# A hand-synchronised raw Bass kernel for the whole decoder layer: LoRA attention, gated long convolution, top-4 expert FFN and three post-layernorms

A Trainium2 kernel in raw Bass, reviewed for correctness before it was run.

## The reference

~~~python
import numpy as np
import jax
import jax.numpy as jnp
def _softmax(x, axis=-1):
    return jax.nn.softmax(x, axis=axis)
def _gelu(x):
    return jax.nn.gelu(x, approximate=True)
def _silu(x):
    return jax.nn.silu(x)
def _sigmoid(x):
    return jax.nn.sigmoid(x)
def _layernorm(x, axis=-1, eps=1e-05):
    m = jnp.mean(x, axis=axis, keepdims=True)
    v = jnp.var(x, axis=axis, keepdims=True)
    return (x - m) / jnp.sqrt(v + eps)
def _scatter_add(tgt, idx, src, axis=0):
    return tgt.at[idx].add(src)
def _segment_sum(src, seg, n):
    return jax.ops.segment_sum(src, seg, n)
kernel_name = 'mk_decoder_postln_d1_seqx_r8_ccca5e'
def setup_inputs(seed: int=0):
    np.random.seed(seed)
    _w = jnp.asarray
    def _rec_inputs():
        import jax
        import jax.numpy as jnp
        _rk = jax.random.key(seed)
        x = -0.0002928 + 1 * jax.random.normal(jax.random.fold_in(_rk, 1), (8, 128, 256), jnp.float32)
        _lenS = 128 - jax.random.randint(jax.random.fold_in(_rk, 7), (8,), 0, max(1, 128 // 4) + 1, jnp.int32)
        _lenS2 = 128 - jax.random.randint(jax.random.fold_in(_rk, 8), (8,), 0, max(1, 128 // 4) + 1, jnp.int32)
        fside_S2_0 = -0.00337071 + 1.01897 * jax.random.normal(jax.random.fold_in(_rk, 11), (128,), jnp.float32)
        _ctx_2048P = jax.random.normal(jax.random.fold_in(_rk, 12), (8, 16, 256), jnp.float32)
        _ctx_2048c = jax.random.dirichlet(jax.random.fold_in(_rk, 512), 0.3 * jnp.ones((16,), jnp.float32), (8, 128))
        _ctx_2048t = jnp.einsum('bsk,bkd->bsd', _ctx_2048c, _ctx_2048P)
        _ctx_2048t = _ctx_2048t * jax.lax.rsqrt(jnp.mean(jnp.square(_ctx_2048t)) + 1e-12) * 0.953939
        ctx_2048 = 0.000675642 + 1.00031 * (_ctx_2048t + 0.3 * jax.random.normal(jax.random.fold_in(_rk, 612), (8, 128, 256), jnp.float32))
        return (x, fside_S2_0, ctx_2048)
    x, fside_S2_0, ctx_2048 = _rec_inputs()
    def _L0_attn_setup():
        import jax, jax.numpy as jnp
        import numpy as np
        DIM = 256
        HEADS = 16
        HEAD_DIM = DIM // HEADS
        RANK = 16
        ALPHA = 8.0
        SCALING = ALPHA / RANK
        SCALE = HEAD_DIM ** (-0.5)
        def lora_linear(x, W, b, Bm, Am):
            out = jnp.einsum('bld,od->blo', x, W) + b
            upd = jnp.einsum('blr,or->blo', jnp.einsum('bld,rd->blr', x, Bm), Am)
            return out + SCALING * upd
        def _split(t):
            B, L, D = t.shape
            return t.reshape(B, L, HEADS, HEAD_DIM).transpose(0, 2, 1, 3)
        key = jax.random.key(seed)
        ks = jax.random.split(key, 20)
        B, L = (4, 256)
        x = jax.random.normal(ks[0], (B, L, DIM), dtype=jnp.float32)
        s = 0.02
        inp = {'x': x}
        for i, name in enumerate(['q', 'k', 'v', 'o']):
            inp[f'W{name}'] = jax.random.normal(ks[1 + 4 * i], (DIM, DIM), jnp.float32) * s
            inp[f'b{name}'] = jax.random.normal(ks[2 + 4 * i], (DIM,), jnp.float32) * s
            inp[f'B{name}'] = jax.random.normal(ks[3 + 4 * i], (RANK, DIM), jnp.float32) * s
            inp[f'A{name}'] = jax.random.uniform(ks[4 + 4 * i], (DIM, RANK), jnp.float32, -0.1, 0.1)
        return inp
    _L0_attn_all = _L0_attn_setup()
    _L0_attn_in = {k: v for k, v in _L0_attn_all.items() if k in ('Wq', 'bq', 'Bq', 'Aq', 'Wk', 'bk', 'Bk', 'Ak', 'Wv', 'bv', 'Bv', 'Av', 'Wo', 'bo', 'Bo', 'Ao')}
    del _L0_attn_all
    def _L0_xattn_setup():
        import jax, jax.numpy as jnp
        import numpy as np
        key = jax.random.key(seed)
        ks = jax.random.split(key, 5)
        B, D, L, NH = (2, 128, 256, 8)
        H = D // NH
        return {'v': jax.random.normal(ks[0], (B, D, L), jnp.float32), 'k': jax.random.normal(ks[1], (H, L), jnp.float32) * 0.1, 'bias': jax.random.normal(ks[2], (D,), jnp.float32), 'x1': jax.random.normal(ks[3], (B, D, L), jnp.float32), 'x2': jax.random.normal(ks[4], (B, D, L), jnp.float32), 'num_heads': NH}
    _L0_xattn_all = _L0_xattn_setup()
    _L0_xattn_in = {k: v for k, v in _L0_xattn_all.items() if k in ('k',)}
    del _L0_xattn_all
    def _L0_ffn_setup():
        import jax, jax.numpy as jnp
        import numpy as np
        TOP_K = 4
        key = jax.random.key(seed)
        k1, k2, k3, k4 = jax.random.split(key, 4)
        B, S, D, E, H, O = (4, 256, 256, 8, 128, 256)
        scale = 0.02
        return {'x': jax.random.normal(k1, (B, S, D), dtype=jnp.float32), 'wg': jax.random.normal(k2, (D, E), dtype=jnp.float32) * scale, 'w1': jax.random.normal(k3, (E, H, D), dtype=jnp.float32) * scale, 'w2': jax.random.normal(k4, (E, O, H), dtype=jnp.float32) * scale}
    _L0_ffn_all = _L0_ffn_setup()
    _L0_ffn_in = {k: v for k, v in _L0_ffn_all.items() if k in ('wg', 'w1', 'w2')}
    del _L0_ffn_all
    return {'x': x, 'fside_S2_0': fside_S2_0, 'ctx_2048': ctx_2048, 'L0_attn_Wq': _L0_attn_in['Wq'], 'L0_attn_bq': _L0_attn_in['bq'], 'L0_attn_Bq': _L0_attn_in['Bq'], 'L0_attn_Aq': _L0_attn_in['Aq'], 'L0_attn_Wk': _L0_attn_in['Wk'], 'L0_attn_bk': _L0_attn_in['bk'], 'L0_attn_Bk': _L0_attn_in['Bk'], 'L0_attn_Ak': _L0_attn_in['Ak'], 'L0_attn_Wv': _L0_attn_in['Wv'], 'L0_attn_bv': _L0_attn_in['bv'], 'L0_attn_Bv': _L0_attn_in['Bv'], 'L0_attn_Av': _L0_attn_in['Av'], 'L0_attn_Wo': _L0_attn_in['Wo'], 'L0_attn_bo': _L0_attn_in['bo'], 'L0_attn_Bo': _L0_attn_in['Bo'], 'L0_attn_Ao': _L0_attn_in['Ao'], 'L0_xattn_k': _L0_xattn_in['k'], 'L0_ffn_wg': _L0_ffn_in['wg'], 'L0_ffn_w1': _L0_ffn_in['w1'], 'L0_ffn_w2': _L0_ffn_in['w2']}
def reference(x, fside_S2_0, ctx_2048, L0_attn_Wq, L0_attn_bq, L0_attn_Bq, L0_attn_Aq, L0_attn_Wk, L0_attn_bk, L0_attn_Bk, L0_attn_Ak, L0_attn_Wv, L0_attn_bv, L0_attn_Bv, L0_attn_Av, L0_attn_Wo, L0_attn_bo, L0_attn_Bo, L0_attn_Ao, L0_xattn_k, L0_ffn_wg, L0_ffn_w1, L0_ffn_w2):
    import jax
    import jax.numpy as jnp
    def _L0_attn_ref(x, Wq, bq, Bq, Aq, Wk, bk, Bk, Ak, Wv, bv, Bv, Av, Wo, bo, Bo, Ao):
        import jax, jax.numpy as jnp
        import numpy as np
        DIM = 256
        HEADS = 16
        HEAD_DIM = DIM // HEADS
        RANK = 16
        ALPHA = 8.0
        SCALING = ALPHA / RANK
        SCALE = HEAD_DIM ** (-0.5)
        def lora_linear(x, W, b, Bm, Am):
            out = jnp.einsum('bld,od->blo', x, W) + b
            upd = jnp.einsum('blr,or->blo', jnp.einsum('bld,rd->blr', x, Bm), Am)
            return out + SCALING * upd
        def _split(t):
            B, L, D = t.shape
            return t.reshape(B, L, HEADS, HEAD_DIM).transpose(0, 2, 1, 3)
        q = _split(lora_linear(x, Wq, bq, Bq, Aq))
        k = _split(lora_linear(x, Wk, bk, Bk, Ak))
        v = _split(lora_linear(x, Wv, bv, Bv, Av))
        scores = jnp.einsum('bhqd,bhkd->bhqk', q, k) * SCALE
        attn = jax.nn.softmax(scores, axis=-1)
        out = jnp.einsum('bhqk,bhkd->bhqd', attn, v)
        B, H, L, hd = out.shape
        out = out.transpose(0, 2, 1, 3).reshape(B, L, H * hd)
        return lora_linear(out, Wo, bo, Bo, Ao)
    def _L0_xattn_ref(v, k, bias, x1, x2, num_heads):
        import jax, jax.numpy as jnp
        import numpy as np
        B, D, L = v.shape
        H = D // num_heads
        fft_size = 2 * L
        vr = v.reshape(B, H, num_heads, L)
        x1r = x1.reshape(B, H, num_heads, L)
        x2r = x2.reshape(B, H, num_heads, L)
        kv = vr[:, :, :, None, :] * x2r[:, :, None, :, :]
        k_f = jnp.fft.rfft(k.astype(jnp.float32), n=fft_size)
        y = jnp.fft.irfft(jnp.fft.rfft(kv, n=fft_size) * k_f[None, :, None, None, :], n=fft_size)[..., :L]
        skip = bias.astype(jnp.float32).reshape(H, num_heads)[None, :, :, None, None]
        y = y + kv * skip
        out = jnp.einsum('bhijl,bhil->bhjl', y, x1r)
        return out.reshape(B, D, L)
    def _L0_ffn_ref(x, wg, w1, w2):
        import jax, jax.numpy as jnp
        import numpy as np
        TOP_K = 4
        B, S, D = x.shape
        xt = x.reshape(B * S, D)
        gate = xt @ wg
        top_val, top_idx = jax.lax.top_k(gate, TOP_K)
        gs = jax.nn.softmax(top_val, axis=-1)
        gs_eff = jnp.ones_like(gs) + gs - jax.lax.stop_gradient(gs)
        h = jax.nn.relu(jnp.einsum('nd,ehd->neh', xt, w1))
        out_all = jnp.einsum('neh,eoh->neo', h, w2)
        out_k = jnp.take_along_axis(out_all, top_idx[:, :, None], axis=1)
        out = jnp.einsum('nk,nko->no', gs_eff, out_k)
        return out.reshape(B, S, -1)
    x = _layernorm(x + _L0_attn_ref(x, L0_attn_Wq, L0_attn_bq, L0_attn_Bq, L0_attn_Aq, L0_attn_Wk, L0_attn_bk, L0_attn_Bk, L0_attn_Ak, L0_attn_Wv, L0_attn_bv, L0_attn_Bv, L0_attn_Av, L0_attn_Wo, L0_attn_bo, L0_attn_Bo, L0_attn_Ao), axis=-1)
    x = _layernorm(x + _L0_xattn_ref(x, L0_xattn_k, fside_S2_0, ctx_2048, ctx_2048, 8), axis=-1)
    x = _layernorm(x + _L0_ffn_ref(x, L0_ffn_wg, L0_ffn_w1, L0_ffn_w2), axis=-1)
    return x
_drawn_inputs = setup_inputs
def setup_inputs(seed=0):
    import zlib
    import numpy as np
    out = dict(_drawn_inputs(seed))
    spreads = {}
    factors = {'L0_attn_Wq': 8.0,
     'L0_attn_bq': 8.0,
     'L0_attn_Bq': 8.0,
     'L0_attn_Aq': 8.0,
     'L0_attn_Wk': 8.0,
     'L0_attn_bk': 64.0,
     'L0_attn_Bk': 8.0,
     'L0_attn_Ak': 8.0,
     'L0_attn_Wv': 3.843,
     'L0_attn_bv': 5.07,
     'L0_attn_Bv': 8.0,
     'L0_attn_Av': 8.0,
     'L0_attn_Wo': 3.286,
     'L0_attn_Bo': 8.0,
     'L0_attn_Ao': 8.0,
     'L0_attn_bo': 8.0}
    for name, (base, spread) in spreads.items():
        noise = np.random.default_rng([zlib.crc32(name.encode()), seed]).standard_normal(out[name].shape)
        drawn = base * np.exp(spread * noise) if base else spread * noise
        out[name] = jnp.asarray(drawn.astype(out[name].dtype))
    for name, factor in factors.items():
        out[name] = (out[name] * factor).astype(out[name].dtype)
    return out
~~~

## The kernel

A first version; none has passed the check yet.

The kernel runs the whole layer on one core with five engine programs joined by counting semaphores. LoRA updates are first folded into the projection weights. Attention is then software-pipelined over the eight batch entries in groups of four heads, with masked keys and zero-padded values so that full-width matmuls serve 16-wide heads. The causal convolution becomes three Toeplitz matmuls per head, and the skip term a block-ones matmul. The top-4 routing is a rank computation, and expert outputs are accumulated straight into the residual.

~~~python
from contextlib import ExitStack
import concourse.bass as bass
from concourse import mybir
F32 = mybir.dt.float32
I32 = mybir.dt.int32
ALU = mybir.AluOpType
ACT = mybir.ActivationFunctionType
AX = mybir.AxisListType
B = 8
S = 128
D = 256
C = D // 128
HEADS, HD = 16, 16
GROUPS = 4
GH = HEADS // GROUPS
RANK = 16
LORA = 8.0 / RANK
SCALE = HD ** -0.5
NH = 16
CH = S // NH
E, TOP, HID = 8, 4, 128
EPS = 1e-5
NEWTON = 3
NEWTON_OPS = 4 + 3 * NEWTON
MATS = 4
Q, K, V, O = range(MATS)
TOEP_SLOTS = 4
IDENT, BLOCK, HMASK, TRI, CONSTS = 0, 128, 256, 264, 328
def program(nc, x, xT, ctx_rows, ctx_cols, WT, loraB, loraA, bqk, bvo, skip_bias, toep, w1T, w2T, wgT, consts, out):
    with ExitStack() as stack:
        def sb(name, shape, dt=F32):
            return stack.enter_context(nc.sbuf_tensor(name, shape, dt))
        def sem(name):
            return stack.enter_context(nc.semaphore(name))
        x_sb = sb("x_sb", [S, B, D])
        xT_sb = sb("xT_sb", [128, 2, C, S])
        ctx_r = sb("ctx_r", [S, B, D])
        ctx_c = sb("ctx_c", [128, C, B, S])
        w_sb = sb("w_sb", [128, MATS, C, D])
        loraB_sb = sb("loraB_sb", [RANK, MATS, D])
        loraA_sb = sb("loraA_sb", [RANK, MATS, D])
        bqk_sb = sb("bqk_sb", [128, 2, C])
        bvo_sb = sb("bvo_sb", [128, 2, D])
        skip_sb = sb("skip_sb", [128, 1])
        toep_sb = sb("toep_sb", [128, TOEP_SLOTS, 2, 128])
        w1_sb = sb("w1_sb", [128, C, E * HID])
        w2_sb = sb("w2_sb", [HID, E, D])
        wg_sb = sb("wg_sb", [128, C, E])
        const_sb = sb("const_sb", [128, CONSTS])
        ident = const_sb[:, IDENT:IDENT + 128]
        block_ones = const_sb[:, BLOCK:BLOCK + 128]
        head_mask = const_sb[:, HMASK:HMASK + 8].rearrange("p (e w) -> p e w", e=2)
        earlier = const_sb[:, TRI:TRI + E * E]
        qT = sb("qT", [128, 2, C, S])
        kT = sb("kT", [128, 2, C, S])
        kM = sb("kM", [128, 2, C, 2, GH, S])
        vz = sb("vz", [S, 2, C, 2, GH, 2 * HD])
        rowmax = sb("rowmax", [S, 2, GH])
        shifted = sb("shifted", [S, 2, GH * S])
        probs = sb("probs", [S, 2, GH * S])
        probsT = sb("probsT", [S, 2, GH * S])
        ones = sb("ones", [128, 2, 2 * HD])
        inv_sum = sb("inv_sum", [128, C, S])
        attnT = sb("attnT", [128, C, S])
        x1 = sb("x1", [S, B, D])
        x2 = sb("x2", [S, B, D])
        stats = sb("stats", [S, B, 6])
        moments = sb("moments", [S, B, 2])
        nw_v = sb("nw_v", [S, B])
        nw_h = sb("nw_h", [S, B])
        nw_a = sb("nw_a", [S, B])
        rstd = sb("rstd", [S, B])
        vT = sb("vT", [128, C, B, S])
        gated = sb("gated", [S, B, D])
        direct = sb("direct", [S, B, D])
        kv = sb("kv", [128, 2, C, B * CH * CH])
        z = sb("z", [128, 2, C, B * CH * CH])
        mixT = sb("mixT", [128, C, B, S])
        x2T = sb("x2T", [128, C, B * S])
        gateT = sb("gateT", [E, B * S])
        gate = sb("gate", [S, B, E])
        above = sb("above", [S, B, E * E])
        ties = sb("ties", [S, B, E * E])
        rank = sb("rank", [S, B, E])
        chosen = sb("chosen", [S, B, E])
        top = sb("top", [S, B])
        soft = sb("soft", [S, B, E])
        total = sb("total", [S, B])
        weight = sb("weight", [S, B, E])
        hT = sb("hT", [HID, 2, 2 * S])
        final = sb("final", [S, B, D])
        bank = [stack.enter_context(nc.psum_tensor(f"bank{i}", [128, 512], F32)) for i in range(8)]
        ps_scores, ps_turned = bank[0:2], bank[2:4]
        ps_attn, ps_qk, ps_v, ps_o = bank[4], bank[5], bank[6], bank[7]
        ld_w, ld_lora, ld_small, ld_const = sem("ld_w"), sem("ld_lora"), sem("ld_small"), sem("ld_const")
        ld_x, ld_ctx, ld_ffn = sem("ld_x"), sem("ld_ctx"), sem("ld_ffn")
        ld_xT = [sem("ld_xT0"), sem("ld_xT1")]
        ld_toep = [sem(f"ld_toep{i}") for i in range(TOEP_SLOTS)]
        stored = sem("stored")
        lora_done, w_ready, cleared, xb_ready = sem("lora_done"), sem("w_ready"), sem("cleared"), sem("xb_ready")
        qk_done, v_done, qk_ready, v_ready, kM_ready = (
            sem("qk_done"), sem("v_done"), sem("qk_ready"), sem("v_ready"), sem("kM_ready"))
        scores_done, max_ready, shifted_ready, probs_ready, turned_done, probsT_ready = (
            sem("scores_done"), sem("max_ready"), sem("shifted_ready"), sem("probs_ready"), sem("turned_done"),
            sem("probsT_ready"))
        pv_done, inv_ready, attnT_ready, o_done = sem("pv_done"), sem("inv_ready"), sem("attnT_ready"), sem("o_done")
        x1_summed, x1_stats, x1_moments, x1_ready = (
            sem("x1_summed"), sem("x1_stats"), sem("x1_moments"), sem("x1_ready"))
        newton = sem("newton")
        vT_done, vT_ready, gated_ready, blocks_done, direct_ready, base_ready = (
            sem("vT_done"), sem("vT_ready"), sem("gated_ready"), sem("blocks_done"), sem("direct_ready"),
            sem("base_ready"))
        kv_ready, conv_done, z_ready, mixT_ready = sem("kv_ready"), sem("conv_done"), sem("z_ready"), sem("mixT_ready")
        mix_done, x2_summed, x2_stats, x2_moments, x2_ready = (
            sem("mix_done"), sem("x2_summed"), sem("x2_stats"), sem("x2_moments"), sem("x2_ready"))
        x2T_done, x2T_ready, gateT_done, gateT_ready, gate_done, gating, gate_exp = (
            sem("x2T_done"), sem("x2T_ready"), sem("gateT_done"), sem("gateT_ready"), sem("gate_done"),
            sem("gating"), sem("gate_exp"))
        h_done, h_ready, expert_done, combined = sem("h_done"), sem("h_ready"), sem("expert_done"), sem("combined")
        x3_stats, x3_moments, final_ready = sem("x3_stats"), sem("x3_moments"), sem("final_ready")
        block = stack.enter_context(nc.Block())
        @block.sync
        def _(sp):
            sp.dma_start(loraB_sb[:], loraB).then_inc(ld_lora, 16)
            sp.dma_start(loraA_sb[:], loraA).then_inc(ld_lora, 16)
            sp.dma_start(w_sb[:], WT).then_inc(ld_w, 16)
            sp.dma_start(xT_sb[:, 0], xT[0]).then_inc(ld_xT[0], 16)
            sp.dma_start(const_sb[:], consts).then_inc(ld_const, 16)
            sp.dma_start(xT_sb[:, 1], xT[1]).then_inc(ld_xT[1], 16)
            sp.dma_start(x_sb[:], x.rearrange("b s d -> s b d")).then_inc(ld_x, 16)
            for h in range(TOEP_SLOTS):
                sp.dma_start(toep_sb[:, h], toep[h]).then_inc(ld_toep[h], 16)
            sp.dma_start(ctx_r[:], ctx_rows.rearrange("b s d -> s b d")).then_inc(ld_ctx, 16)
            sp.dma_start(ctx_c[:], ctx_cols).then_inc(ld_ctx, 16)
            sp.dma_start(w1_sb[:], w1T).then_inc(ld_ffn, 16)
            sp.dma_start(w2_sb[:], w2T).then_inc(ld_ffn, 16)
            sp.dma_start(wg_sb[:], wgT).then_inc(ld_ffn, 16)
            with sp.Fori(2, B - 1, 2) as i:
                for slot in range(2):
                    sp.wait_ge(v_done, i + slot - 1)
                    sp.dma_start(xT_sb[:, slot], xT[bass.ds(i + slot, 1)].rearrange("o p c s -> (o p) c s")
                                 ).then_inc(ld_xT[slot], 16)
            with sp.Fori(TOEP_SLOTS, NH - TOEP_SLOTS + 1, TOEP_SLOTS) as i:
                for slot in range(TOEP_SLOTS):
                    sp.wait_ge(conv_done, 2 * (i + slot - TOEP_SLOTS) + 2)
                    sp.dma_start(toep_sb[:, slot], toep[bass.ds(i + slot, 1)].rearrange("o p k m -> (o p) k m")
                                 ).then_inc(ld_toep[slot], 16)
            with sp.Fori(0, B) as b:
                sp.wait_ge(final_ready, b + 1)
                sp.dma_start(out[bass.ds(b, 1)].rearrange("o s d -> (o s) d"),
                             final[:, bass.ds(b, 1), :].rearrange("s o d -> s (o d)")).then_inc(stored, 16)
            sp.wait_ge(stored, 16 * B)
        @block.scalar
        def _(act):
            act.dma_start(bqk_sb[:], bqk).then_inc(ld_small, 16)
            act.dma_start(bvo_sb[:], bvo.partition_broadcast(128)).then_inc(ld_small, 16)
            act.dma_start(skip_sb[:], skip_bias).then_inc(ld_small, 16)
            def qk_out(b, slot):
                act.wait_ge(qk_done, b + 1)
                for c in range(C):
                    for m, buf in ((Q, qT), (K, kT)):
                        nc.scalar.activation(buf[:, slot, c], ps_qk[:, (2 * c + m) * S:(2 * c + m + 1) * S],
                                             ACT.Identity, bias=bqk_sb[:, m, c:c + 1]).then_inc(qk_ready, 1)
            def exp(G, par, first=False):
                act.wait_ge(shifted_ready, G + 1)
                if not first:
                    act.wait_ge(turned_done, G - 1)
                nc.scalar.activation(probs[:, par], shifted[:, par], ACT.Exp, scale=SCALE).then_inc(probs_ready, 1)
            def turned_out(G, par, first=False):
                act.wait_ge(turned_done, G + 1)
                if not first:
                    act.wait_ge(pv_done, G - 1)
                nc.scalar.copy(probsT[:, par], ps_turned[par][:]).then_inc(probsT_ready, 1)
            def step(b, slot, first=False, last=False):
                for g in range(GROUPS):
                    G = GROUPS * b + g
                    exp(G, g % 2, first and g < 2)
                    if g == 0 and not last:
                        if not first:
                            act.wait_ge(scores_done, GROUPS * b)
                            act.wait_ge(kM_ready, 4 * b)
                        qk_out(b + 1, 1 - slot)
                    turned_out(G, g % 2, first and g < 2)
            act.wait_ge(ld_small, 48)
            qk_out(0, 0)
            step(0, 0, first=True)
            with act.Fori(1, B - 2, 2) as i:
                step(i, 1)
                step(i + 1, 0)
            step(B - 1, 1, last=True)
            for b2 in range(B // 2):
                act.wait_ge(vT_done, b2 + 1)
                nc.scalar.copy(vT[:, :, 2 * b2:2 * b2 + 2, :],
                               bank[b2 % 4][:].rearrange("p (b c s) -> p c b s", b=2, c=C)).then_inc(vT_ready, 1)
            for b2 in range(B // 2):
                act.wait_ge(x2T_done, b2 + 1)
                nc.scalar.copy(x2T[:].rearrange("p c (b s) -> p c b s", b=B)[:, :, 2 * b2:2 * b2 + 2, :],
                               bank[4 + b2 % 2][:].rearrange("p (b c s) -> p c b s", b=2, c=C)).then_inc(x2T_ready, 1)
            for n in range(2):
                act.wait_ge(gateT_done, n + 1)
                nc.scalar.copy(gateT[:, n * 512:(n + 1) * 512], bank[6 + n][0:E, :]).then_inc(gateT_ready, 1)
            def relu(k, slot, first=False):
                act.wait_ge(h_done, k + 1)
                if not first:
                    act.wait_ge(expert_done, k - 1)
                nc.scalar.activation(hT[:, slot], bank[slot][:, 0:2 * S], ACT.Relu).then_inc(h_ready, 1)
            relu(0, 0, True)
            act.wait_ge(gating, GATE_SHIFTED)
            nc.scalar.activation(soft[:], soft[:], ACT.Exp).then_inc(gate_exp, 1)
            for e in range(1, E):
                relu(e, e % 2, e < 2)
            with act.Fori(1, B // 2) as p:
                for e in range(E):
                    relu(E * p + e, e % 2)
        @block.gpsimd
        def _(pool):
            nc.gpsimd.memset(ones[:], 0.0).then_inc(cleared, 1)
            nc.gpsimd.memset(vz[:], 0.0).then_inc(cleared, 1)
            pool.wait_ge(cleared, 1)
            nc.gpsimd.memset(ones[:, 0, 0:HD], 1.0).then_inc(cleared, 1)
            nc.gpsimd.memset(ones[:, 1, HD:2 * HD], 1.0).then_inc(cleared, 1)
            def mask_keys(b, slot):
                for c in range(C):
                    pool.wait_ge(qk_ready, 4 * b + 2 * c + 2)
                    for e in range(2):
                        nc.gpsimd.tensor_tensor(
                            kM[:, slot, c, e], kT[:, slot, c].unsqueeze(1).to_broadcast([128, GH, S]),
                            head_mask[:, e].unsqueeze(2).to_broadcast([128, GH, S]), ALU.mult).then_inc(kM_ready, 1)
            pool.wait_ge(ld_const, 16)
            mask_keys(0, 0)
            mask_keys(1, 1)
            pool.wait_ge(ld_x, 16)
            pool.wait_ge(ld_small, 48)
            nc.gpsimd.tensor_tensor(x_sb[:], x_sb[:], bvo_sb[:, 1].unsqueeze(1).to_broadcast([S, B, D]),
                                    ALU.add).then_inc(xb_ready, 1)
            with pool.Fori(2, B - 1, 2) as i:
                for slot in range(2):
                    pool.wait_ge(scores_done, GROUPS * (i + slot) - GROUPS)
                    mask_keys(i + slot, slot)
            def products(h, slot, first=False):
                if not first:
                    pool.wait_ge(conv_done, 2 * h - 2)
                for c in range(C):
                    nc.gpsimd.tensor_tensor(
                        kv[:, slot, c].rearrange("p (b i j) -> p b i j", b=B, i=CH),
                        vT[:, c, :, bass.ds(CH * h, CH)].unsqueeze(3).to_broadcast([128, B, CH, CH]),
                        ctx_c[:, c, :, bass.ds(CH * h, CH)].unsqueeze(2).to_broadcast([128, B, CH, CH]),
                        ALU.mult).then_inc(kv_ready, 1)
            pool.wait_ge(ld_ctx, 32)
            pool.wait_ge(vT_ready, B // 2)
            products(0, 0, True)
            products(1, 1, True)
            with pool.Fori(2, NH - 5, 4) as i:
                for u in range(4):
                    products(i + u, u % 2)
            products(NH - 2, 0)
            products(NH - 1, 1)
            for b in range(B):
                pool.wait_ge(direct_ready, b + 1)
                nc.gpsimd.tensor_tensor(x1[:, b], x1[:, b], direct[:, b], ALU.add).then_inc(base_ready, 1)
        @block.vector
        def _(dve):
            def newton_rstd(n, done):
                cut = slice(0, n)
                v, hv, a, y = nw_v[:, cut], nw_h[:, cut], nw_a[:, cut], rstd[:, cut]
                var = moments[:, cut, 1]
                nc.vector.tensor_scalar(v, var, EPS, None, ALU.add).then_inc(newton, 1)
                dve.wait_ge(newton, done + 1)
                nc.vector.tensor_scalar(y.bitcast(I32), v.bitcast(I32), 1, None, ALU.arith_shift_right).then_inc(newton, 1)
                nc.vector.tensor_scalar(hv, v, -0.5, None, ALU.mult).then_inc(newton, 1)
                dve.wait_ge(newton, done + 3)
                nc.vector.tensor_scalar(y.bitcast(I32), y.bitcast(I32), -1.0, float(0x5F3759DF), ALU.mult,
                                        ALU.add).then_inc(newton, 1)
                for k in range(NEWTON):
                    at = done + 4 + 3 * k
                    dve.wait_ge(newton, at)
                    nc.vector.tensor_tensor(a, y, y, ALU.mult).then_inc(newton, 1)
                    dve.wait_ge(newton, at + 1)
                    nc.vector.tensor_tensor(a, a, hv, ALU.mult).then_inc(newton, 1)
                    dve.wait_ge(newton, at + 2)
                    nc.vector.scalar_tensor_tensor(out=y, in0=a, scalar=1.5, in1=y, op0=ALU.add,
                                                   op1=ALU.mult).then_inc(newton, 1)
                dve.wait_ge(newton, done + NEWTON_OPS)
            dve.wait_ge(ld_w, 16)
            for m in range(MATS):
                dve.wait_ge(lora_done, m + 1)
                nc.vector.scalar_tensor_tensor(
                    out=w_sb[:, m].rearrange("p c d -> p (c d)"), in0=bank[m][:], scalar=LORA,
                    in1=w_sb[:, m].rearrange("p c d -> p (c d)"), op0=ALU.mult, op1=ALU.add).then_inc(w_ready, 1)
            def v_out(b, slot):
                dve.wait_ge(v_done, b + 1)
                for e in range(2):
                    cut = lambda t: t.rearrange("p (c w e d) -> p c w e d", c=C, w=GH, e=2)[:, :, :, e, :]
                    nc.vector.tensor_tensor(vz[:, slot, :, e, :, HD * e:HD * (e + 1)], cut(ps_v[:, 0:D]),
                                            cut(bvo_sb[:, 0]), ALU.add).then_inc(v_ready, 1)
            def shift(G, par, first=False):
                dve.wait_ge(scores_done, G + 1)
                scores = ps_scores[par][:].rearrange("p (h k) -> p h k", h=GH)
                nc.vector.tensor_reduce(rowmax[:, par], scores, AX.X, ALU.max).then_inc(max_ready, 1)
                dve.wait_ge(max_ready, G + 1)
                if not first:
                    dve.wait_ge(probs_ready, G - 1)
                nc.vector.tensor_tensor(shifted[:, par].rearrange("p (h k) -> p h k", h=GH), scores,
                                        rowmax[:, par].unsqueeze(2).to_broadcast([S, GH, S]),
                                        ALU.subtract).then_inc(shifted_ready, 1)
            def normalise(b):
                dve.wait_ge(pv_done, GROUPS * b + GROUPS)
                nc.vector.reciprocal(inv_sum[:].rearrange("p c s -> p (c s)"), ps_attn[:, D:2 * D]).then_inc(inv_ready, 1)
                dve.wait_ge(inv_ready, b + 1)
                nc.vector.tensor_tensor(attnT[:].rearrange("p c s -> p (c s)"), ps_attn[:, 0:D],
                                        inv_sum[:].rearrange("p c s -> p (c s)"), ALU.mult).then_inc(attnT_ready, 1)
            def residual(b):
                at = bass.ds(b, 1)
                one = lambda t: t[:, at, :].rearrange("p o d -> p (o d)")
                dve.wait_ge(o_done, b + 1)
                nc.vector.tensor_tensor(one(x1), ps_o[:, 0:D], one(x_sb), ALU.add).then_inc(x1_summed, 1)
                dve.drain()
                nc.vector.bn_stats(one(stats), one(x1)).then_inc(x1_stats, 1)
            def step(b, slot, first=False, last=False):
                G = GROUPS * b
                shift(G, 0, first)
                shift(G + 1, 1, first)
                if not first:
                    normalise(b - 1)
                shift(G + 2, 0)
                if not last:
                    v_out(b + 1, 1 - slot)
                shift(G + 3, 1)
                if not first:
                    residual(b - 1)
            dve.wait_ge(ld_small, 48)
            dve.wait_ge(cleared, 4)
            v_out(0, 0)
            step(0, 0, first=True)
            dve.wait_ge(xb_ready, 1)
            with dve.Fori(1, B - 2, 2) as i:
                step(i, 1)
                step(i + 1, 0)
            step(B - 1, 1, last=True)
            normalise(B - 1)
            residual(B - 1)
            dve.wait_ge(x1_stats, B)
            for b in range(B):
                nc.vector.bn_aggr(moments[:, b], stats[:, b]).then_inc(x1_moments, 1)
            dve.wait_ge(x1_moments, B)
            newton_rstd(B, 0)
            for b in range(B):
                nc.vector.tensor_scalar(x1[:, b], x1[:, b], moments[:, b, 0:1], rstd[:, b:b + 1], ALU.subtract,
                                        ALU.mult).then_inc(x1_ready, 1)
            dve.wait_ge(ld_ctx, 32)
            for b in range(B):
                dve.wait_ge(x1_ready, b + 1)
                nc.vector.scalar_tensor_tensor(out=gated[:, b], in0=x1[:, b], scalar=skip_sb[:, 0:1], in1=ctx_r[:, b],
                                               op0=ALU.mult, op1=ALU.mult).then_inc(gated_ready, 1)
            for b in range(B):
                if b % 2 == 0:
                    dve.wait_ge(blocks_done, b // 2 + 1)
                nc.vector.tensor_tensor(direct[:, b], bank[4 + b // 2][:, (b % 2) * D:(b % 2 + 1) * D], ctx_r[:, b],
                                        ALU.mult).then_inc(direct_ready, 1)
            def gather(h, par, first=False):
                if not first:
                    dve.wait_ge(mixT_ready, 2 * h - 2)
                for c in range(C):
                    dve.wait_ge(conv_done, 2 * h + c + 1)
                    nc.vector.tensor_tensor(
                        z[:, par, c].rearrange("p (b i j) -> p b i j", b=B, i=CH),
                        bank[2 * par + c][:].rearrange("p (b i j) -> p b i j", b=B, i=CH),
                        ctx_c[:, c, :, bass.ds(CH * h, CH)].unsqueeze(3).to_broadcast([128, B, CH, CH]),
                        ALU.mult).then_inc(z_ready, 1)
                for c in range(C):
                    dve.wait_ge(z_ready, 2 * h + c + 1)
                    nc.vector.tensor_reduce(mixT[:, c, :, bass.ds(CH * h, CH)],
                                            z[:, par, c].rearrange("p (b i j) -> p b j i", b=B, i=CH),
                                            AX.X, ALU.add).then_inc(mixT_ready, 1)
            gather(0, 0, True)
            gather(1, 1, True)
            with dve.Fori(2, NH - 1, 2) as i:
                for u in range(2):
                    gather(i + u, u)
            for b in range(B):
                dve.wait_ge(mix_done, b // 2 + 1)
                dve.wait_ge(base_ready, b + 1)
                nc.vector.tensor_tensor(x2[:, b], bank[4 + b // 2][:, (b % 2) * D:(b % 2 + 1) * D], x1[:, b],
                                        ALU.add).then_inc(x2_summed, 1)
                dve.wait_ge(x2_summed, b + 1)
                nc.vector.bn_stats(stats[:, b], x2[:, b]).then_inc(x2_stats, 1)
                dve.wait_ge(x2_stats, b + 1)
                nc.vector.bn_aggr(moments[:, b], stats[:, b]).then_inc(x2_moments, 1)
            dve.wait_ge(x2_moments, B)
            newton_rstd(B, NEWTON_OPS)
            for b in range(B):
                nc.vector.tensor_scalar(x2[:, b], x2[:, b], moments[:, b, 0:1], rstd[:, b:b + 1], ALU.subtract,
                                        ALU.mult).then_inc(x2_ready, 1)
            step_no = [0]
            def link(ins):
                step_no[0] += 1
                ins.then_inc(gating, 1)
                dve.wait_ge(gating, step_no[0])
            pair = [S, B, E, E]
            four = lambda t: t[:].rearrange("p b (e f) -> p b e f", e=E)
            dve.wait_ge(gate_done, 1)
            link(nc.vector.tensor_copy(gate[:].rearrange("p b e -> p (b e)"), bank[2][:, 0:B * E]))
            link(nc.vector.tensor_reduce(top[:], gate[:], AX.X, ALU.max))
            link(nc.vector.tensor_tensor(soft[:], gate[:], top[:].unsqueeze(2).to_broadcast([S, B, E]), ALU.subtract))
            assert step_no[0] == GATE_SHIFTED
            theirs = gate[:].unsqueeze(2).to_broadcast(pair)
            own = gate[:].unsqueeze(3).to_broadcast(pair)
            link(nc.vector.tensor_tensor(four(above), theirs, own, ALU.is_gt))
            link(nc.vector.tensor_tensor(four(ties), theirs, own, ALU.is_equal))
            link(nc.vector.tensor_tensor(ties[:], ties[:], earlier.unsqueeze(1).to_broadcast([S, B, E * E]), ALU.mult))
            link(nc.vector.tensor_tensor(above[:], above[:], ties[:], ALU.add))
            link(nc.vector.tensor_reduce(rank[:], four(above), AX.X, ALU.add))
            link(nc.vector.tensor_scalar(chosen[:], rank[:], float(TOP), None, ALU.is_lt))
            dve.wait_ge(gate_exp, 1)
            link(nc.vector.tensor_tensor(soft[:], soft[:], chosen[:], ALU.mult))
            link(nc.vector.tensor_reduce(total[:], soft[:], AX.X, ALU.add))
            link(nc.vector.reciprocal(total[:], total[:]))
            link(nc.vector.tensor_tensor(soft[:], soft[:], total[:].unsqueeze(2).to_broadcast([S, B, E]), ALU.mult))
            link(nc.vector.tensor_scalar(weight[:], soft[:], 1.0, None, ALU.add))
            link(nc.vector.tensor_tensor(weight[:], weight[:], soft[:], ALU.subtract))
            link(nc.vector.tensor_tensor(weight[:], weight[:], chosen[:], ALU.mult))
            def combine(p, e, first=False):
                k = E * p + e
                dve.wait_ge(expert_done, k + 1)
                for u in range(2):
                    if not first:
                        dve.wait_ge(combined, 2 * k + u - 1)
                    row = x2[:, bass.ds(2 * p + u, 1), :].rearrange("p o d -> p (o d)")
                    nc.vector.scalar_tensor_tensor(
                        out=row, in0=bank[4 + e % 2][:, u * D:(u + 1) * D],
                        scalar=weight[:, bass.ds(2 * p + u, 1), e:e + 1].rearrange("p o d -> p (o d)"), in1=row,
                        op0=ALU.mult, op1=ALU.add).then_inc(combined, 1)
            def finish(p):
                one = lambda t, u: t[:, bass.ds(2 * p + u, 1), :].rearrange("p o d -> p (o d)")
                for u in range(2):
                    dve.drain()
                    nc.vector.bn_stats(stats[:, u], one(x2, u)).then_inc(x3_stats, 1)
                    dve.drain()
                    nc.vector.bn_aggr(moments[:, u], stats[:, u]).then_inc(x3_moments, 1)
                dve.wait_ge(x3_moments, 2 * p + 2)
                newton_rstd(2, NEWTON_OPS * (p + 2))
                for u in range(2):
                    nc.vector.tensor_scalar(one(final, u), one(x2, u), moments[:, u, 0:1],
                                            rstd[:, u:u + 1], ALU.subtract, ALU.mult
                                            ).then_inc(final_ready, 1)
            for e in range(E):
                combine(0, e, e == 0)
            finish(0)
            with dve.Fori(1, B // 2) as p:
                for e in range(E):
                    combine(p, e)
                finish(p)
        @block.tensor
        def _(pe):
            mm = nc.tensor.matmul
            pe.wait_ge(ld_lora, 32)
            for m in range(MATS):
                for c in range(C):
                    last = mm(bank[m][:, c * D:(c + 1) * D], loraB_sb[:, m, c * 128:(c + 1) * 128], loraA_sb[:, m],
                              start=True, stop=True)
                last.then_inc(lora_done, 1)
            def project_qk(b, slot, first=False):
                pe.wait_ge(ld_xT[slot], 8 * (b - slot) + 16)
                if not first:
                    pe.wait_ge(qk_ready, 4 * b)
                for c in range(C):
                    for m in (Q, K):
                        at = 2 * c + m
                        for d in range(C):
                            last = mm(ps_qk[:, at * S:(at + 1) * S], w_sb[:, m, d, c * 128:(c + 1) * 128],
                                      xT_sb[:, slot, d], start=(d == 0), stop=(d == C - 1))
                last.then_inc(qk_done, 1)
            def project_v(b, slot, first=False):
                if not first:
                    pe.wait_ge(v_ready, 2 * b)
                for d in range(C):
                    last = mm(ps_v[:, 0:D], xT_sb[:, slot, d], w_sb[:, V, d], start=(d == 0), stop=(d == C - 1))
                last.then_inc(v_done, 1)
            def scores(b, g, slot, first=False):
                c, e = g // 2, g % 2
                if e == 0:
                    pe.wait_ge(qk_ready, 4 * b + 2 * c + 1)
                pe.wait_ge(kM_ready, 4 * b + 2 * c + e + 1)
                if not first:
                    pe.wait_ge(shifted_ready, GROUPS * b + g - 1)
                mm(ps_scores[e][:], qT[:, slot, c], kM[:, slot, c, e].rearrange("p w s -> p (w s)"), start=True,
                   stop=True).then_inc(scores_done, 1)
            def turn(G, par, first=False):
                pe.wait_ge(probs_ready, G + 1)
                if not first:
                    pe.wait_ge(probsT_ready, G - 1)
                for n in range(GH):
                    last = nc.tensor.transpose(ps_turned[par][:, n * S:(n + 1) * S], probs[:, par, n * S:(n + 1) * S], ident)
                last.then_inc(turned_done, 1)
            def weigh(b, g, slot, first=False):
                c, e = g // 2, g % 2
                G = GROUPS * b + g
                pe.wait_ge(probsT_ready, G + 1)
                if g == 0:
                    pe.wait_ge(v_ready, 2 * b + 2)
                    if not first:
                        pe.wait_ge(attnT_ready, b)
                for part in range(2):
                    for w in range(GH):
                        rows = slice(32 * w, 32 * w + 32)
                        lhsT = vz[:, slot, c, e, w] if part == 0 else ones[:, e]
                        last = mm(ps_attn[rows, part * D + c * S:part * D + (c + 1) * S], lhsT,
                                  probsT[:, e, w * S:(w + 1) * S], start=(g == 0 and part == 0),
                                  stop=(g == GROUPS - 1 and part == 1), skip_group_check=True)
                last.then_inc(pv_done, 1)
            def project_o(b, first=False):
                pe.wait_ge(attnT_ready, b + 1)
                if first:
                    pe.wait_ge(w_ready, MATS)
                else:
                    pe.wait_ge(x1_summed, b)
                for c in range(C):
                    last = mm(ps_o[:, 0:D], attnT[:, c], w_sb[:, O, c], start=(c == 0), stop=(c == C - 1))
                last.then_inc(o_done, 1)
            def step(b, slot, first=False, last=False):
                for g in range(GROUPS):
                    if g < GROUPS - 1:
                        scores(b, g + 1, slot, first and g == 0)
                    elif not last:
                        scores(b + 1, 0, 1 - slot)
                    if g == 0 and not last:
                        project_qk(b + 1, 1 - slot)
                    if g == 1 and not last:
                        project_v(b + 1, 1 - slot)
                    if g == 2 and not first:
                        project_o(b - 1, isinstance(b, int) and b == 1)
                    turn(GROUPS * b + g, g % 2, first and g < 2)
                    if g > 0:
                        weigh(b, g - 1, slot, first)
                    elif not first:
                        weigh(b - 1, GROUPS - 1, 1 - slot)
            pe.wait_ge(w_ready, K + 1)
            project_qk(0, 0, True)
            pe.wait_ge(w_ready, MATS)
            project_v(0, 0, True)
            pe.wait_ge(ld_const, 16)
            pe.wait_ge(cleared, 4)
            scores(0, 0, 0, True)
            step(0, 0, first=True)
            with pe.Fori(1, B - 2, 2) as i:
                step(i, 1)
                step(i + 1, 0)
            step(B - 1, 1, last=True)
            weigh(B - 1, GROUPS - 1, 1)
            project_o(B - 1)
            pe.wait_ge(probsT_ready, GROUPS * B)
            for b in range(B):
                pe.wait_ge(x1_ready, b + 1)
                for c in range(C):
                    at = (b % 2) * D + c * 128
                    last = nc.tensor.transpose(bank[b // 2][:, at:at + 128], x1[:, b, c * 128:(c + 1) * 128], ident)
                if b % 2:
                    last.then_inc(vT_done, 1)
            for b in range(B):
                pe.wait_ge(gated_ready, b + 1)
                last = mm(bank[4 + b // 2][:, (b % 2) * D:(b % 2 + 1) * D], block_ones, gated[:, b], start=True, stop=True)
                if b % 2:
                    last.then_inc(blocks_done, 1)
            def convolve(h, par, slot, first=False):
                pe.wait_ge(ld_toep[slot], 4 * (h - slot) + 16)
                pe.wait_ge(kv_ready, 2 * h + 2)
                if not first:
                    pe.wait_ge(z_ready, 2 * h - 2)
                near, far = toep_sb[:, slot, 0], toep_sb[:, slot, 1]
                mm(bank[2 * par][:], near, kv[:, par, 0], start=True, stop=True).then_inc(conv_done, 1)
                mm(bank[2 * par + 1][:], far, kv[:, par, 0], start=True, stop=False)
                mm(bank[2 * par + 1][:], near, kv[:, par, 1], start=False, stop=True).then_inc(conv_done, 1)
            pe.wait_ge(vT_ready, B // 2)
            convolve(0, 0, 0, True)
            convolve(1, 1, 1, True)
            with pe.Fori(2, NH - 5, TOEP_SLOTS) as i:
                for u in range(TOEP_SLOTS):
                    convolve(i + u, u % 2, (2 + u) % TOEP_SLOTS)
            convolve(NH - 2, 0, 2)
            convolve(NH - 1, 1, 3)
            pe.wait_ge(direct_ready, B)
            pe.wait_ge(mixT_ready, 2 * NH)
            for b in range(B):
                for c in range(C):
                    at = (b % 2) * D + c * 128
                    last = nc.tensor.transpose(bank[4 + b // 2][:, at:at + 128], mixT[:, c, b], ident)
                if b % 2:
                    last.then_inc(mix_done, 1)
            pe.wait_ge(x2_summed, B)
            for b in range(B):
                pe.wait_ge(x2_ready, b + 1)
                if b >= 4 and b % 2 == 0:
                    pe.wait_ge(x2T_ready, b // 2 - 1)
                for c in range(C):
                    at = (b % 2) * D + c * 128
                    last = nc.tensor.transpose(bank[4 + b // 2 % 2][:, at:at + 128], x2[:, b, c * 128:(c + 1) * 128], ident)
                if b % 2:
                    last.then_inc(x2T_done, 1)
            pe.wait_ge(ld_ffn, 48)
            for n in range(2):
                pe.wait_ge(x2T_ready, 2 * n + 2)
                for c in range(C):
                    last = mm(bank[6 + n][0:E, :], wg_sb[:, c], x2T[:, c, n * 512:(n + 1) * 512], start=(c == 0),
                              stop=(c == C - 1))
                last.then_inc(gateT_done, 1)
            def hidden(p, e, first=False):
                k = E * p + e
                if not first:
                    pe.wait_ge(h_ready, k - 1)
                for c in range(C):
                    last = mm(bank[e % 2][:, 0:2 * S], w1_sb[:, c, e * HID:(e + 1) * HID],
                              x2T[:, c, bass.ds(2 * S * p, 2 * S)], start=(c == 0), stop=(c == C - 1))
                last.then_inc(h_done, 1)
            def expert(p, e, first=False):
                k = E * p + e
                pe.wait_ge(h_ready, k + 1)
                if not first:
                    pe.wait_ge(combined, 2 * k - 2)
                for u in range(2):
                    last = mm(bank[4 + e % 2][:, u * D:(u + 1) * D], hT[:, e % 2, u * S:(u + 1) * S], w2_sb[:, e],
                              start=True, stop=True)
                last.then_inc(expert_done, 1)
            hidden(0, 0, True)
            pe.wait_ge(gateT_ready, 2)
            for b in range(B):
                last = nc.tensor.transpose(bank[2][:, b * E:(b + 1) * E], gateT[:, b * S:(b + 1) * S], ident[0:E, 0:E])
            last.then_inc(gate_done, 1)
            def pair_of_entries(p, first=False, last=False):
                for e in range(E):
                    if e < E - 1:
                        hidden(p, e + 1, first and e == 0)
                    elif not last:
                        hidden(p + 1, 0)
                    expert(p, e, first and e < 2)
            pair_of_entries(0, first=True)
            with pe.Fori(1, B // 2 - 1) as p:
                pair_of_entries(p)
            pair_of_entries(B // 2 - 1, last=True)
GATE_SHIFTED = 3
INS = ["x", "xT", "ctx_rows", "ctx_cols", "WT", "loraB", "loraA", "bqk", "bvo", "skip_bias", "toep", "w1T", "w2T",
       "wgT", "consts"]
def kernel(**inputs):
    import numpy as np
    import concourse.bacc as bacc
    from concourse.bass_utils import run_bass_kernel_spmd
    a = {k: np.asarray(v) for k, v in inputs.items()}
    x, ctx = a["x"], a["ctx_2048"]
    names = "qkvo"
    chunked = lambda t: t.reshape(C, 128, -1).transpose(1, 0, 2)
    k = a["L0_xattn_k"]
    padded = np.zeros((NH, 128 + D), k.dtype)
    padded[:, 128:] = k
    m, l = np.arange(128)[:, None], np.arange(128)[None, :]
    toep = np.stack([padded[:, 128 + 128 * part + l - m] for part in range(2)], axis=2)
    consts = np.zeros((128, CONSTS), np.float32)
    p = np.arange(128)
    consts[p, IDENT + p] = 1
    consts[:, BLOCK:BLOCK + 128] = p[:, None] // CH == p[None, :] // CH
    for e in range(2):
        for w in range(GH):
            consts[:, HMASK + GH * e + w] = p // HD == 2 * w + e
    ex = np.arange(E)
    consts[:, TRI:TRI + E * E] = (ex[None, :] < ex[:, None]).reshape(-1)[None, :]
    arrays = {
        "x": x,
        "xT": x.reshape(B, S, C, 128).transpose(0, 3, 2, 1),
        "ctx_rows": ctx,
        "ctx_cols": ctx.reshape(B, S, C, 128).transpose(3, 2, 0, 1),
        "WT": np.stack([chunked(a[f"L0_attn_W{n}"].T) for n in names], axis=1),
        "loraB": np.stack([a[f"L0_attn_B{n}"] for n in names], axis=1),
        "loraA": np.stack([a[f"L0_attn_A{n}"].T for n in names], axis=1),
        "bqk": np.stack([a[f"L0_attn_b{n}"].reshape(C, 128).T for n in "qk"], axis=1),
        "bvo": np.stack([a[f"L0_attn_b{n}"] for n in "vo"], axis=0),
        "skip_bias": a["fside_S2_0"].reshape(S, 1),
        "toep": toep,
        "w1T": chunked(a["L0_ffn_w1"].transpose(2, 0, 1).reshape(D, E * HID)),
        "w2T": a["L0_ffn_w2"].transpose(2, 0, 1),
        "wgT": chunked(a["L0_ffn_wg"]),
        "consts": consts,
    }
    arrays = {f"in_{n}": np.ascontiguousarray(v) for n, v in arrays.items()}
    nc = bacc.Bacc("TRN2", target_bir_lowering=False, num_devices=1)
    args = [nc.dram_tensor(f"in_{n}", arrays[f"in_{n}"].shape, mybir.dt.from_np(arrays[f"in_{n}"].dtype),
                           kind="ExternalInput").ap() for n in INS]
    out = nc.dram_tensor("out", (B, S, D), F32, kind="ExternalOutput").ap()
    program(nc, *args, out)
    r = run_bass_kernel_spmd(nc, [arrays], core_ids=[0])
    return r.results[0]["out"]
~~~

## The check

The check is the build for the chip, then a run in the instruction-level simulator with its race detector on. The run must end, and the outputs must be finite and agree with the reference within bounds. The ways it can end:

A. it passes
B. a data race: two accesses to the same memory (SBUF, PSUM or DRAM) that nothing orders, a PSUM bank conflict among them
C. a semaphore race: a wait that different increments can meet, or an increment or clear that is not ordered with a wait and can change what the wait sees
D. deadlock or hang: instructions wait on each other for ever, whether the build finds the cycle, the simulator stops, or the run times out
E. NaN or inf turns up in an output or on the way
F. wrong values: finite, but they differ from the reference by more than the check allows
G. a read of memory that was never written or still holds another tile's data, or an access out of bounds
H. the build refuses the kernel: no space, an operand or instruction that the hardware rules do not allow, or a check of the builder such as low-precision accumulation
I. the chip stops the program with an error

## The review, before the run

**Space.** The SBUF tensors sum to about 200,020 bytes per partition: sixteen 8 KiB tiles, `kM` at 16 KiB, eight at 4 KiB, and small ones. The Trainium skill's SBUF page gives about 208 KiB usable, so this fits. PSUM is exactly eight banks. There are about 70 semaphores, each incremented by one engine or by DMAs only.

**Attention pipeline.**
- `ps_scores[e]`: PE waits `shifted_ready >= 4b+g-1`, which is the subtract of group G-2. Safe.
- `ps_turned` and `probsT`: `probsT_ready >= G-1` and `pv_done >= G-1` cover both reuses.
- `qT`/`kT`: entry b+1 overwrites b-1 after `scores_done >= 4b` and `kM_ready >= 4b`.
- `kM`: Pool waits `scores_done >= 4(b-1)`, so entry b-2 has been read.
- `attnT` is single-buffered. `normalise(b)` follows `residual(b-1)`, which waited `o_done >= b`, so the old read is over.
- `vz`: `v_out(b+1)` follows `normalise(b-1)`, which waited `pv_done >= 4b`.
- `xT_sb`: the reload waits `v_done >= b-1`. PE's `8*(b-slot)+16` gives 16, 32, 48, 64 per slot.
- `project_o(..., isinstance(b, int) and b == 1)` never takes its first branch, because b is a loop value. The other branch waits `x1_summed >= 0`. PE had already waited `w_ready >= MATS`, so nothing is lost.

**PSUM flags in `weigh`.** The start flag is set only for g=0, part 0, once per 32-row quadrant. It clears that quadrant's bits across the bank. The later columns (128, 256, 384) therefore overwrite on first touch and accumulate on second touch. By the skill's PSUM page this is correct. `skip_group_check=True` covers the unusual grouping.

**Bank conflicts.** In each phase every bank has one reading engine, and PE returns only after that reader's semaphore. Phase changes are covered by `w_ready`, `probsT_ready >= 32`, `x1_ready`, `vT_ready`, `direct_ready >= 8`, `x2_summed >= 8` and `x2T_ready`. Bank 5 at the end of attention is covered through `kM_ready` 32, which follows `qk_ready` 32.

**Convolution.** `kv` waits `conv_done >= 2h-2`, and the PSUM banks wait `z_ready >= 2h-2`. Toeplitz slots wait `conv_done >= 2(h-4)+2`. Loop heads 2–13 plus 14 and 15 use slot h%4 correctly. Toeplitz indices span 1 to 383 of 384. Pool's in-place write of `x1` follows `vT_ready` 4 and `direct_ready`, so PE and VectorE have finished reading.

**FFN.** Totals are 32 hidden, 32 expert and 64 `combined`. The wait `2k+u-1` names the previous update of that row. `newton` stands at 26 when `finish(0)` begins, which matches `NEWTON_OPS*(p+2)`.

**Same-engine dependencies.** Reads after writes on VectorE carry a semaphore wait or `dve.drain()`. Pool waits `cleared >= 1` before rewriting `ones`; Pool completes in order, so only the first memset can meet it.

**Deadlock.** Walking steps 0 and 1 on all engines, each wait is met by an instruction whose own waits are earlier. ACT's pause on `gating` between `relu(0)` and `relu(1)` is also satisfied, since `gate_done` needs only `gateT_ready` and `hidden(0, 0)`.

**Numerics.** The softmax is max-shifted, so its sums are at least 1. The bit-trick seed loses low integer bits in fp32, but three Newton steps repair it. Tie order in the rank matches `top_k`. Head masks, LoRA orientation and skip factoring agree with the reference.

**Operands.** Broadcast tensor_tensor patterns use at most three free dimensions, and no instruction takes two PSUM inputs.

**Least trust.** Builder acceptance is the weakest point. `nc.gpsimd.memset(vz[:], 0.0)` passes five free dimensions and relies on contiguous ones being merged. `combine` uses a loop-indexed pointer scalar from `weight`. `weigh` writes 32-row outputs up to partition 96, which the skill's TensorE page allows. Next comes whether the race detector honours `dve.drain()`.

Chances: A 0.64, B 0.08, C 0.02, D 0.03, E 0.02, F 0.06, G 0.02, H 0.12, I 0.01.

Forecast: A

## The result

The version passed the check.

## Why

The version passed, so the build, the ordering and the numbers were all accepted. No variant with a part left out was run. The slips below come from reading the code and are not run.

**Start flag in `weigh`.** One bank holds weighted values in columns 0–255 and probability sums in columns 256–511. `start=(g == 0 and part == 0)` fires once for each 32-row slice of `ps_attn`. By the per-quadrant rule the review cites, it clears that slice's bits over the whole bank.

Group 0's sums, and both parts of group 2, then overwrite. Groups 1 and 3 accumulate. The zero halves of `vz` and `ones` keep the two heads of a slice on separate rows. Had the flag been `start=(g == 0)` for both parts, part 1 would have cleared part 0's bits. Group 1 would then have overwritten group 0's head with zeros.

**Reuse of bank 4.** `weigh(b, 0)` restarts the bank that `normalise(b-1)` reads. Only `pe.wait_ge(attnT_ready, b)` separates them. `project_o(b - 1)` comes later in PE's code, and PE's earlier waits for scores and `turn` reach no further than `shift(4b+1)`, which precedes `normalise(b-1)`. Without that line, new values could replace old ones before they were read.

**Attention buffers.** Many waits here are backed by PE's order. For instance, `scores(G)` follows `turn(G-2)`, which already waited `probs_ready >= G-1`. That exp had itself waited for the subtract that read the score bank. The `attnT` reuse is also covered by `pv_done`, because `weigh(b, 3)` follows `project_o(b - 1)` on PE.

**Convolution.** These guards are single.
- Pool waits `conv_done >= 2h-2`, so head h-2 has been consumed before `kv` is rewritten.
- PE waits `z_ready >= 2h-2` before rewriting a bank pair.
- The Toeplitz reload for head h waits `conv_done >= 2*(h-4)+2`. With +1, the reload could overtake the third matmul, which still reads `near`.

The slot counts agree as well. `4 * (h - slot) + 16` gives 16, 32, 48 and 64 against one increment of 16 per load.

**Experts.** `expert(k)` waits `combined >= 2k-2`, both updates of expert k-2, before it rewrites that bank. `combine` waits `2k+u-1`, which within one pair of entries (e > 0) is the previous update of the same row. `newton` reaches 13, then 26, and each `finish(p)` starts at `13*(p+2)`. A wrong base would let a Newton step read an unfinished value, or wait for a count that never comes.

**VectorE dependencies.** `residual` and `finish` use `dve.drain()` where other places use a semaphore. The run had the race detector on and passed, so this form was accepted in these places.

**Builder acceptance.** The memset of `vz` over five free dimensions, the loop-indexed pointer scalar from `weight`, and outputs starting at partition 96 all built.

**Numbers.** The seed arithmetic with `float(0x5F3759DF)` loses low bits, which three Newton steps restore. The rank comparison plus `earlier` reproduces top-k order on equal gates.

The evidence does not settle the size of the numerical margin, nor how close any fourth and fifth gate values came to swapping. It also does not show which of the redundant attention waits could be removed.

## On a chip

Nothing shown ran on a chip, so speed and the accuracy of the real `Exp` evaluation remain open. So does whether `dve.drain()` makes each write visible to the following `bn_stats` under real timing. This rests on the code, which in `residual` and `finish` puts a drain and no semaphore wait in front of `bn_stats`.

## The review in hindsight

The forecast was right. What decided it was putting numbers on most reuses: `2h-2` for `kv` and the convolution banks, `2k+u-1` for the row updates, `NEWTON_OPS*(p+2)` for `newton`, and the quadrant-by-quadrant account of the start flag in `weigh`.

It named builder acceptance as the weakest point and gave concrete places. Those places built, and the 0.12 left on H was proportionate.

There are small flaws. For `ps_attn` the review never quotes `pe.wait_ge(attnT_ready, b)`, though that is the only line guarding the restart of bank 4. The general sentence "PE returns only after that reader's semaphore" stands in for it. The attention list treats all waits alike and does not say which are already implied by PE's order. "Up to partition 96" should read as starting at partition 96. The deadlock argument walks steps 0 and 1 plus one point in the FFN, and leaves the rest to pattern.

## What to carry to other kernels

In a hand-synchronised kernel, list for each reused buffer or bank the wait, or one per reading engine, that separates the last reads from the next write, and check each count for a general trip and for the first. Separate the waits that engine order already implies from those that stand alone, and check the latter first. Where several accumulations share a PSUM bank, follow the start flag bank by quadrant, because one extra start can silently turn a later add into an overwrite.
